# A change to a kernel

A Trainium2 kernel in Tile for eight cores. Each change is traced through the code before it is run; then its result is given, and at the end why.

## The inputs

From the reference program:

~~~python
kernel_name = 'mk_adj_ffn_d2_adj_r2_eb4aef'
~~~

The reference program's inputs, by name, type and shape, before any split over the cores:

~~~text
x: bfloat16 [8192, 128]
adj: bfloat16 [8192, 8192]
L0_gnn_W: bfloat16 [128, 128]
L0_ffn_gate_w: bfloat16 [128, 8]
L0_ffn_gate_b: bfloat16 [8]
L0_ffn_W1: bfloat16 [8, 128, 256]
L0_ffn_b1: bfloat16 [8, 256]
L0_ffn_W2: bfloat16 [8, 256, 128]
L0_ffn_b2: bfloat16 [8, 128]
L1_gnn_weight: bfloat16 [256, 128]
L1_gnn_bias: bfloat16 [128]
L1_ffn_Wg: bfloat16 [128, 8]
L1_ffn_bg: bfloat16 [8]
L1_ffn_W1: bfloat16 [8, 128, 256]
L1_ffn_b1: bfloat16 [8, 256]
L1_ffn_W2: bfloat16 [8, 256, 128]
L1_ffn_b2: bfloat16 [8, 128]
~~~

## The kernel

This version passes the check below.

~~~python
import concourse.bass as bass
import concourse.tile as tile
from concourse import mybir
BF = mybir.dt.bfloat16
F32 = mybir.dt.float32
ALU = mybir.AluOpType
ACTF = mybir.ActivationFunctionType
ET = mybir.EngineType
AXX = mybir.AxisListType.X
GROUPS = [list(range(8))]
P = 128
NT = 8
NR = 8
EPS = 1e-5
AB = 20
STAGES = [(t, 0, 4) for t in range(6)] + [(6, 0, 2), (6, 2, 2), (7, 0, 2), (7, 2, 2)]
def input_shard_spec():
    return {"adj": (("core_a", "core_b", "hbm"), None)}
def kernel(tc, ins, outs):
    nc = tc.nc
    x, adj, out = ins["x"], ins["adj"], outs[0]
    PE, DVE, ACT, POOL = nc.tensor, nc.vector, nc.scalar, nc.gpsimd
    with (
        tc.sbuf_pool(name="const", bufs=1) as cp,
        tc.sbuf_pool(name="keep", bufs=1) as kp,
        tc.psum_pool(name="acc", bufs=2) as accp,
        tc.psum_pool(name="ph", bufs=3) as php,
        tc.psum_pool(name="py", bufs=2) as pyp,
        tc.psum_pool(name="misc", bufs=1) as mp,
        tc.sbuf_pool(name="small", bufs=2) as sp,
        tc.manual_schedule(engines={ET.PE, ET.DVE, ET.Activation, ET.Pool, ET.SP}),
    ):
        adjT = kp.tile([P, NT, 32, P], F32, name="adjT")
        adjv = adjT[:].bitcast(BF).rearrange("p t b (m q) -> p t b m q", q=2)
        xown = kp.tile([P, NT, P], BF, name="xown")
        xcur = kp.tile([P, NT, P], F32, name="xcur")
        xs = kp.tile([P, NR, NT, P], BF, name="xs")
        yall = xs
        ymine = kp.tile([P, NT, P], BF, name="ymine")
        dis = kp.tile([P, NT], F32, name="dis")
        oall = adjT[:, 0, :, :].bitcast(BF).rearrange("p b m -> p (b m)").rearrange(
            "p (r i d) -> p r i d", r=NR, i=NT)
        omine = ymine
        r0 = nc.sync.partition_id() * 1024
        nc.sync.dma_start(out=xown[:].rearrange("p (g q) d -> p g (q d)", q=2),
                          in_=x[bass.ds(r0, 1024), :].rearrange("(g p q) d -> p g (q d)", p=P, q=2))
        idf = cp.tile([P, P], F32, name="idf")
        idb = cp.tile([P, P], BF, name="idb")
        POOL.memset(idf[:], 0.0)
        POOL.affine_select(out=idf[:], in_=idf[:], compare_op=ALU.not_equal, fill=1.0,
                           base=0, pattern=[[-1, P]], channel_multiplier=1)
        mhalf = cp.tile([P, 8], F32, name="mhalf")
        POOL.memset(mhalf[:], -0.5)
        onec = cp.tile([P, 1], BF, name="onec")
        DVE.memset(onec[:], 1.0)
        ones1 = cp.tile([1, P], BF, name="ones1")
        DVE.memset(ones1[:], 1.0)
        def rstd(dst, var):
            n = var.shape[1]
            POOL.tensor_scalar(dst, var, EPS, None, ALU.add)
            POOL.tensor_tensor(dst, dst, mhalf[:, 0:n], ALU.pow)
        def ln_tile(mv, i, src):
            bn_one(mv, i, src)()
        def bn_one(mv, i, src):
            st = sp.tile([P, 6], F32, name="bnst", bufs=4)
            DVE.bn_stats(st[:], src)
            return lambda: DVE.bn_aggr(mv[:, i, :], st[:])
        def ln_pair(mv, i, srcs):
            for f in [bn_one(mv, i + n, srcs[n]) for n in range(2)]:
                f()
            rstd(mv[:, i:i + 2, 1], mv[:, i:i + 2, 1])
        w0T = cp.tile([P, P], BF, name="w0T")
        w1g = cp.tile([P, 2, P], BF, name="w1g")
        biasg = cp.tile([1, P], BF, name="biasg")
        W1_0 = cp.tile([P, 8, 256], BF, name="W1_0")
        W2_0 = cp.tile([P, 8, 256], BF, name="W2_0")
        wv = xs[:, :, 0:4, :].rearrange("p g j d -> p g (j d)")
        W1 = [W1_0[:], wv[:, :, 0:256]]
        W2 = [W2_0[:], wv[:, :, 256:512]]
        GB = [cp.tile([P, 8], F32, name=f"GB_{l}") for l in range(2)]
        B1 = [cp.tile([P, 16], F32, name=f"B1_{l}") for l in range(2)]
        B2 = [cp.tile([8, P], BF, name=f"B2_{l}") for l in range(2)]
        zrow = cp.tile([1, 512], BF, name="zrow")
        names = [("L0_ffn_gate_w", "L0_ffn_gate_b", "L0_ffn_W1", "L0_ffn_b1", "L0_ffn_W2", "L0_ffn_b2"),
                 ("L1_ffn_Wg", "L1_ffn_bg", "L1_ffn_W1", "L1_ffn_b1", "L1_ffn_W2", "L1_ffn_b2")]
        raww = cp.tile([P, P], BF, name="raww")
        rawg = [cp.tile([P, 8], BF, name=f"rawg{l}") for l in range(2)]
        rawgb = [cp.tile([1, 8], BF, name=f"rawgb{l}") for l in range(2)]
        rawb = [cp.tile([16, P], BF, name=f"rawb{l}") for l in range(2)]
        dn = cp.tile([P, NT], F32, name="dn")
        cwd = nc.dram_tensor("cw_rows", [2, 2, 8, 512], BF)
        def small_loads():
            yield raww[:], ins["L0_gnn_W"][:, :]
            yield w1g[:], ins["L1_gnn_weight"].rearrange("(t p) f -> p t f", p=P)
            yield biasg[:], ins["L1_gnn_bias"].rearrange("(o f) -> o f", o=1)
            for l in range(2):
                g, gb, a, b, c, d = names[l]
                yield rawg[l][:], ins[g][:, :]
                yield rawgb[l][:], ins[gb].rearrange("(o f) -> o f", o=1)
                yield rawb[l][:], ins[b].rearrange("e (t p) -> (e t) p", p=P)
                yield B2[l][:], ins[d][:, :]
        smalls = small_loads()
        def load_small(n):
            for _ in range(n):
                nxt = next(smalls, None)
                if nxt is not None:
                    nc.sync.dma_start(out=nxt[0], in_=nxt[1])
        def prep_small():
            pw = php.tile([P, P], BF, name="pw", tag="ph")
            PE.transpose(pw[:, 0:P], raww[:], idb[:])
            ACT.copy(w0T[:], pw[:, 0:P])
            yield
            for l in range(2):
                pg = php.tile([P, 8], F32, name="pg", tag="ph")
                PE.matmul(pg[:], lhsT=ones1[:], rhs=rawgb[l][:], start=True, stop=True)
                ACT.copy(GB[l][:], pg[:])
                yield
                pb = php.tile([P, 16], BF, name="pb", tag="ph")
                PE.transpose(pb[:, 0:16], rawb[l][:], idb[0:16, 0:16])
                ACT.copy(B1[l][:], pb[:, 0:16])
                yield
        def load_weights(l, q):
            q.dma_start(out=W1[l], in_=ins[names[l][2]].rearrange("e d h -> d e h"))
            for t in range(2):
                q.dma_start(out=W2[l][:, :, t * P:(t + 1) * P],
                                  in_=ins[names[l][4]].rearrange("e (t p) d -> t p e d", p=P)[t])
        acc = [accp.tile([P, 512], F32, name=f"acc0_{h}", tag="acc") for h in range(2)]
        with (
            tc.sbuf_pool(name="stage", bufs=4) as stp,
            tc.sbuf_pool(name="pha", bufs=1) as pa,
        ):
            junk = pa.tile([P, 2, AB * 32], BF, name="junk")
            colall = pa.tile([P, len(STAGES), 8], F32, name="colall")
            rsA = pa.tile([P, NT, 4], F32, name="rsA")
            adjr = adj.rearrange("(t u m) (a j) -> t u a m j", u=4, m=32, a=4)
            stages = {}
            def load(t):
                for u in range(4):
                    st = stp.tile([P, 2048], BF, name="st")
                    nc.sync.dma_start(out=st[:], in_=adjr[t, u])
                    stages[t, u] = st
            def flip(t, u):
                st = stages.pop((t, u))
                DVE.transpose(adjT[:, t, :, 32 * u:32 * u + 32],
                              st[:].bitcast(F32).rearrange("p (r b k) -> p b r k", r=2, k=16))
                ACT.activation(junk[:], st[:].rearrange("p (r f) -> p r f", r=2)[:, :, 0:AB * 32],
                               ACTF.Copy, accum_out=rsA[:, t, u:u + 1])
            def slots(s):
                t, u0, nu = STAGES[s]
                return [(4 * t + u, q, xs[:, 4 * (t % 2) + u, 2 * (t // 2) + q, :])
                        for u in range(u0, u0 + nu) for q in range(2)]
            fill = []
            def drain(cols, least=0, h=None):
                least = cols - least
                n = 0
                while n < len(fill) and cols > 0:
                    if h is None or fill[n][2] == h:
                        c, f, _ = fill.pop(n)
                        f()
                        cols -= c
                    else:
                        n += 1
                if cols > least:
                    pw = php.tile([P, 512], F32, name="pwarm", tag="ph")
                while cols > least:
                    PE.matmul(pw[:], lhsT=idb[:], rhs=adjv[:, 0, 0:4, :, 0], start=True, stop=True)
                    cols -= 512
            def old_new(s):
                t, u0, nu = STAGES[s]
                c0, w = 32 * u0, 32 * nu
                def piece(b, q, xsl):
                    def f():
                        PE.matmul(acc[t // 4][:, (t % 4) * P + c0:(t % 4) * P + c0 + w], lhsT=xsl,
                                  rhs=adjv[:, t, b, c0:c0 + w, q], start=False, stop=False)
                    return f
                for j in sorted(scaled):
                    for sl in slots(j):
                        fill.append((w, piece(*sl), t // 4))
            scaled, summed = set(), set()
            def new_k(s):
                t, u0, nu = STAGES[max(summed)]
                end = 32 * (u0 + nu)
                full = t + 1 if end == P else t
                def piece(h, b, q, xsl, last):
                    a, z = 4 * h, min(4 * h + 4, full)
                    part = end if full == t and t // 4 == h else 0
                    def f():
                        if z > a:
                            PE.matmul(acc[h][:, 0:(z - a) * P], lhsT=xsl, rhs=adjv[:, a:z, b, :, q],
                                      start=False, stop=last)
                        if part:
                            o = (t % 4) * P
                            PE.matmul(acc[h][:, o:o + end], lhsT=xsl, rhs=adjv[:, t, b, 0:end, q],
                                      start=False, stop=False)
                    c = max(z - a, 0) * P + part
                    if c:
                        fill.append((c, f, h))
                sl = slots(s)
                for n, (b, q, xsl) in enumerate(sl):
                    for h in range(2):
                        piece(h, b, q, xsl, s == len(STAGES) - 1 and n == len(sl) - 1)
                scaled.add(s)
            ccm = tc.collective(replica_groups=GROUPS, shared_outs=[colall[:], xs[:]], sems=len(STAGES) + 1)
            cc = ccm.__enter__()
            sems = cc.sems
            load(0)
            load(1)
            DVE.memset(zrow[:], 0.0)
            for h in range(2):
                PE.matmul(acc[h][:], lhsT=zrow[:, 0:P], rhs=zrow[:], start=True, stop=False)
            warm = sp.tile([P, 1], F32, name="warm")
            ACT.activation(warm[:], mhalf[:, 0:1], ACTF.Gelu)
            mv0 = sp.tile([P, NT, 2], F32, name="mv0")
            for h in range(2):
                for f in [bn_one(mv0, i, xown[:, i, :]) for i in range(4 * h, 4 * h + 4)]:
                    f()
                rstd(mv0[:, 4 * h:4 * h + 4, 1], mv0[:, 4 * h:4 * h + 4, 1])
            flip(0, 0)
            for i in range(NT):
                DVE.tensor_scalar(ymine[:, i, :], xown[:, i, :], mv0[:, i, 0:1], mv0[:, i, 1:2],
                                  ALU.subtract, ALU.mult)
            incx = cc.remote_dma_broadcast_einops(xs[:], ymine[:], remote_sem=sems[-1],
                                                  repeat="R (g k) t d -> S (R k) g t d", sizes={"g": 8})
            flip(0, 1)
            selw = cp.tile([P, 32], F32, name="selw")
            DVE.tensor_reduce(selw[:], idf[:].rearrange("p (a m) -> p m a", a=4), AXX, ALU.add)
            gsel = cp.tile([P, 8], F32, name="gsel")
            DVE.tensor_reduce(gsel[:].rearrange("p (u q) -> p u q", q=2),
                              idf[:].rearrange("p (u k q) -> p u q k", u=4, q=2), AXX, ALU.add)
            ksel = cp.tile([P, 16], F32, name="ksel")
            DVE.tensor_reduce(ksel[:], idf[:].rearrange("p (u k q) -> p k u q", u=4, q=2),
                              mybir.AxisListType.XY, ALU.add)
            DVE.tensor_copy(idb[:], idf[:])
            pds, pscs, incs = {}, {}, {}
            def ev_sum(s):
                t, u0, nu = STAGES[s]
                a, z = 32 * u0, 32 * (u0 + nu)
                pd = pds[s] = php.tile([P, 1], F32, name="pd", tag="ph")
                for b in range(AB, 32):
                    for q in range(2):
                        PE.matmul(pd[a:z], lhsT=adjv[:, t, b, a:z, q], rhs=onec[:],
                                  start=(b == AB and q == 0), stop=False)
                for u in range(u0, u0 + nu):
                    PE.matmul(pd[32 * u:32 * u + 32], lhsT=selw[:], rhs=rsA[:, t, u:u + 1],
                              start=False, stop=True, tile_position=(0, 32 * u))
                old_new(s)
                summed.add(s)
            def ev_deg(s):
                t, u0, nu = STAGES[s]
                a, z = 32 * u0, 32 * (u0 + nu)
                deg = sp.tile([P, 1], F32, name="deg")
                ACT.copy(deg[a:z], pds[s][a:z])
                POOL.tensor_tensor(dn[a:z, t:t + 1], deg[a:z], mhalf[a:z, 0:1], ALU.pow)
                gd = gds[s] = sp.tile([P, 8], F32, name="gd")
                POOL.tensor_scalar(gd[a:z], gsel[a:z], dn[a:z, t:t + 1], None, ALU.mult)
            gds = {}
            def ev_psc(s):
                t, u0, nu = STAGES[s]
                a, z = 32 * u0, 32 * (u0 + nu)
                psc = pscs[s] = pyp.tile([16, 8], F32, name="psc", tag="py")
                PE.matmul(psc[:, 0:2 * nu], lhsT=ksel[a:z], rhs=gds[s][a:z, 2 * u0:2 * (u0 + nu)], start=True, stop=True)
            def ev_row(s):
                n = 2 * STAGES[s][2]
                row = sp.tile([16, 8], F32, name="row")
                ACT.copy(row[:, 0:n], pscs[s][:, 0:n])
                incs[s] = cc.remote_dma_broadcast_einops(colall[:, s, 0:n], row[:, 0:n], remote_sem=sems[s],
                                                         repeat="R k c -> S (R k) c")
            def ev_wait(s):
                if s == 0:
                    cc.wait_inc(sems[-1], incx, acquire=[xs[:]])
                cc.wait_inc(sems[s], incs[s], acquire=[colall[:, s, 0:2 * STAGES[s][2]]])
            def ev_scale(s):
                for n, (b, q, xsl) in enumerate(slots(s)):
                    c = colall[:, s, n:n + 1]
                    if s < 6 and n >= 6:
                        POOL.tensor_scalar(xsl, xsl, c, None, ALU.mult)
                    else:
                        DVE.tensor_scalar(xsl, xsl, c, None, ALU.mult)
                new_k(s)
            def ev_dis(t):
                h0 = 64 * (t % 2)
                pdis = pyp.tile([P, 2], F32, name="pdis", tag="py")
                for q in range(2):
                    PE.matmul(pdis[h0:h0 + 64, q:q + 1],
                              lhsT=idf[:].rearrange("p (k q) -> p q k", q=2)[:, q, :], rhs=dn[:, t:t + 1],
                              start=True, stop=True)
                ACT.copy(dis[h0:h0 + 64, 2 * (t // 2):2 * (t // 2) + 2], pdis[h0:h0 + 64, :])
            prep = prep_small()
            order = [(t, u) for t in range(NT) for u in range(4)]
            end = {s: 4 * t + u0 + nu - 1 for s, (t, u0, nu) in enumerate(STAGES)}
            LS = len(STAGES) - 1
            for n, (t, u) in enumerate(order):
                if u == 0:
                    if t + 2 < NT:
                        load(t + 2)
                    if t:
                        load_small(3)
                if n >= 2:
                    flip(t, u)
                for s in range(LS, -1, -1):
                    for f, d in ((ev_sum, 0), (ev_deg, 0), (ev_psc, 1), (ev_row, 1), (ev_wait, 3), (ev_scale, 4)):
                        if n == end[s] + d:
                            f(s)
                if u == 3 and t >= 1:
                    ev_dis(t - 1)
                if n >= 21:
                    next(prep, None)
                ends = n in end.values()
                drain((1700 if ends else 2700) if n >= 16 else 2000, 1200 if n >= 12 else 0)
            s = LS
            drain(2000, 0, 0)
            ev_psc(s)
            ev_row(s)
            ev_wait(s - 1)
            ev_scale(s - 1)
            ev_dis(NT - 1)
            load_weights(0, nc.scalar)
            left = 4800
            for h in range(2):
                n = min(left, sum(c for c, _, hh in fill if hh == h))
                drain(n, 0, h)
                left -= n
            ev_wait(s)
            ev_scale(s)
            drain(10 ** 9, 0, 0)
            ccm.__exit__(None, None, None)
        with (
            tc.sbuf_pool(name="hid", bufs=11) as hp,
            tc.sbuf_pool(name="cwb", bufs=4) as cbp,
            tc.sbuf_pool(name="work", bufs=2) as wk,
        ):
            class Half:
                pass
            def run(fs):
                for f in fs:
                    f()
            def unpermute(half, a):
                aggT = wk.tile([P, 512], BF, name="aggT")
                ACT.copy(aggT[:].rearrange("d (g q p) -> d g q p", g=2, q=2),
                         a[half][:].rearrange("d (g p q) -> d g q p", g=2, q=2))
                return aggT
            def norm_in(half, upd):
                S = Half()
                S.half, S.h, S.cb, S.xf, S.weighted = half, {}, {}, [], set()
                S.nd = 4
                mv = sp.tile([P, 4, 2], F32, name="mv")
                def step1(i):
                    upd(i)
                    upd(i + 1)
                def step2(i):
                    ln_pair(mv, i, [xcur[:, half * 4 + i + n, :] for n in range(2)])
                def xf(i, eng):
                    x_ = wk.tile([P, P], F32, name="xf", bufs=4)
                    eng.tensor_scalar(x_[:], xcur[:, half * 4 + i, :], mv[:, i, 0:1], mv[:, i, 1:2],
                                      ALU.subtract, ALU.mult)
                    S.xf.append(x_)
                S.upd = [lambda i=i: step1(i) for i in (0, 2)]
                S.ln = [lambda i=i: step2(i) for i in (0, 2)]
                S.xfs = lambda *engs: [xf(i, e) for i, e in enumerate(engs)]
                return S
            def norm_T(S, now=True):
                pt = php.tile([P, 4, P], F32, name="ptn", tag="ph")
                for i in range(4):
                    PE.transpose(pt[:, i, :], S.xf[i][:], idf[:])
                S.xb = wk.tile([P, 512], BF, name="xnT")
                S.xlo = wk.tile([P, 512], BF, name="xlo", bufs=1)
                ACT.copy(S.xb[:], pt[:].rearrange("p a b -> p (a b)"))
                S.low = lambda: DVE.tensor_tensor(S.xlo[:], pt[:].rearrange("p a b -> p (a b)"), S.xb[:], ALU.subtract)
                if now:
                    S.low()
            def bc(ap):
                return ap.unsqueeze(2).broadcast_to([P, 4, 8])
            def logits(l, S):
                S.pl = mp.tile([P, 4, 8], F32, name="pl", tag="misc")
                for i in range(4):
                    for n, t in enumerate((S.xb, S.xlo)):
                        PE.matmul(S.pl[:, i, :], lhsT=t[:, i * P:(i + 1) * P], rhs=rawg[l][:], start=(n == 0), stop=(n == 1))
            def route1(l, S):
                logits(l, S)
                lg = S.lg = sp.tile([P, 4, 8], F32, name="lg")
                top = sp.tile([P, 4, 8], F32, name="top")
                S.m = sp.tile([P, 4, 8], F32, name="m")
                DVE.tensor_tensor(lg[:], S.pl[:], GB[l][:].unsqueeze(1).broadcast_to([P, 4, 8]), ALU.add)
                for i in range(4):
                    DVE.max(top[:, i, :], lg[:, i, :])
                if l == 0:
                    S.sh = sp.tile([P, 4, 8], F32, name="sh")
                    DVE.tensor_tensor(S.sh[:], lg[:], bc(top[:, :, 0]), ALU.subtract)
                DVE.tensor_tensor(S.m[:], lg[:], bc(top[:, :, 1]), ALU.is_ge)
                S.cw = S.m
                S.cwb = sp.tile([P, 4, 8], BF, name="cwb")
                if l:
                    DVE.tensor_copy(S.cwb[:], S.m[:])
            def route2(S):
                sh, m = S.sh, S.m
                th = sp.tile([P, 4, 8], F32, name="th")
                ex = sp.tile([P, 4, 8], F32, name="ex")
                ssum = sp.tile([P, 4], F32, name="ssum")
                rsum = sp.tile([P, 4], F32, name="rsum")
                S.cw = sp.tile([P, 4, 8], F32, name="cw")
                ACT.activation(th[:], sh[:], ACTF.Tanh, scale=0.5)
                DVE.tensor_scalar(sh[:], th[:], -1.0, 1.0, ALU.mult, ALU.add)
                DVE.reciprocal(sh[:], sh[:])
                DVE.scalar_tensor_tensor(ex[:], th[:], 1.0, sh[:], ALU.add, ALU.mult)
                DVE.tensor_reduce(ssum[:], ex[:], AXX, ALU.add)
                DVE.tensor_tensor(m[:], m[:], ex[:], ALU.mult)
                DVE.reciprocal(rsum[:], ssum[:])
                DVE.tensor_tensor(S.cw[:], m[:], bc(rsum[:]), ALU.mult)
                DVE.tensor_tensor(S.cwb[:], m[:], bc(rsum[:]), ALU.mult)
            def rows(l, S, copy):
                pc = mp.tile([8, 512], BF, name="pc", tag="misc")
                for i in range(4):
                    PE.transpose(pc[:, i * P:(i + 1) * P], S.cwb[:, i, :], idb[:])
                S.cwT = sp.tile([8, 512], BF, name="cwT")
                copy(S.cwT[:], pc[:])
            def spread(l, S):
                nc.sync.dma_start(out=cwd[l, S.half], in_=S.cwT[:])
                for e in range(S.nd, 8, 2):
                    t = cbp.tile([P, 2, 512], BF, name="cb")
                    nc.sync.dma_start(out=t[:], in_=cwd[l, S.half][e:e + 2, :].unsqueeze(0).broadcast_to([P, 2, 512]))
                    S.cb[e], S.cb[e + 1] = t[:, 0, :], t[:, 1, :]
            def mm1(l, S, u, warm):
                e, hh = u // 2, u % 2
                if hh == 0:
                    S.h[e] = hp.tile([P, 2, 512], BF, name="hT")
                ph = php.tile([P, 512], F32, name="ph", tag="ph")
                if warm:
                    PE.matmul(ph[:, 0:256], lhsT=idb[:], rhs=adjv[:, 4:6, 0, :, 0], start=True, stop=True)
                PE.matmul(ph[:], lhsT=W1[l][:, e, hh * P:(hh + 1) * P], rhs=S.xb[:], start=True, stop=True)
                ACT.activation(S.h[e][:, hh, :], ph[:], ACTF.Gelu, bias=B1[l][:, u:u + 1])
            def direct(l, S, e):
                py = pyp.tile([P, 4, P], F32, name="pyd", tag="py")
                for i in range(4):
                    for hh in range(2):
                        PE.matmul(py[:, i, :], lhsT=S.h[e][:, hh, i * P:(i + 1) * P],
                                  rhs=W2[l][:, e, hh * P:(hh + 1) * P], start=(hh == 0), stop=(hh == 1))
                for i in range(4):
                    ii = S.half * 4 + i
                    DVE.scalar_tensor_tensor(xcur[:, ii, :], py[:, i, :], S.cw[:, i, e:e + 1], xcur[:, ii, :],
                                             ALU.mult, ALU.add)
            def weight(S, e, c=slice(0, 2)):
                h = S.h[e]
                DVE.tensor_tensor(h[:, c, :], h[:, c, :], S.cb[e].unsqueeze(1).broadcast_to([P, c.stop - c.start, 512]),
                                  ALU.mult)
            def before(S, e):
                weight(S, e)
                S.weighted.add(e)
            def scaled(l, S, e):
                h = S.h[e]
                cuts = (slice(0, 1), slice(1, 2)) if e == 7 else (slice(0, 2),)
                if e == S.nd:
                    S.py = pyp.tile([P, 4, P], F32, name="py", tag="py")
                    PE.matmul(S.py[:].rearrange("p a b -> p (a b)"), lhsT=zrow[:, 0:P], rhs=zrow[:], start=True, stop=False)
                    for i in range(4):
                        PE.matmul(S.py[:, i, :], lhsT=S.cwT[:, i * P:(i + 1) * P], rhs=B2[l][:], start=False, stop=False)
                for c in cuts:
                    if e not in S.weighted:
                        weight(S, e, c)
                    for i in range(4):
                        for hh in range(c.start, c.stop):
                            PE.matmul(S.py[:, i, :], lhsT=h[:, hh, i * P:(i + 1) * P],
                                      rhs=W2[l][:, e, hh * P:(hh + 1) * P], start=False,
                                      stop=(e == 7 and i == 3 and hh == 1))
            def add_py(S, i, to):
                ii = 4 * S.half + i
                DVE.tensor_tensor(to[:, ii:ii + 2, :], S.py[:, i:i + 2, :], xcur[:, ii:ii + 2, :], ALU.add)
            def expert(l, S, e):
                (direct if e < S.nd else scaled)(l, S, e)
            def layer(l, S0, S1, steps, warm):
                for u in range(34):
                    if u < 32:
                        mm1(l, (S0, S1)[u // 16], u % 16, u in warm)
                    for v, f in steps:
                        if v == u:
                            f()
            def experts(l, S, units):
                return [(u, lambda e=e: expert(l, S, e)) for e, u in enumerate(units)]
            cc0, waits = [], []
            def upd0(half, po):
                def f(i):
                    ii = half * 4 + i
                    DVE.scalar_tensor_tensor(xcur[:, ii, :], po[:, i, :], dis[:, ii:ii + 1], xown[:, ii, :],
                                             ALU.mult, ALU.add)
                return f
            def start0(half, aggT):
                po = pyp.tile([P, 4, P], F32, name="po", tag="py")
                for i in range(4):
                    PE.matmul(po[:, i, :], lhsT=aggT[:, i * P:(i + 1) * P], rhs=w0T[:], start=True, stop=True)
                return norm_in(half, upd0(half, po))
            def open0():
                ccm = tc.collective(replica_groups=GROUPS, shared_outs=[xs[:]], sems=4)
                cc0.extend([ccm, ccm.__enter__()])
            def norm_y(S, i):
                if i == 0:
                    S.mvy = sp.tile([P, 4, 2], F32, name="mvy")
                add_py(S, i, xcur)
                ln_pair(S.mvy, i, [xcur[:, S.half * 4 + i + n, :] for n in range(2)])
            def send_y(S, i):
                i0 = S.half * 4 + i
                for n in range(2):
                    DVE.tensor_scalar(ymine[:, i0 + n, :], xcur[:, i0 + n, :], S.mvy[:, i + n, 0:1],
                                      S.mvy[:, i + n, 1:2], ALU.subtract, ALU.mult)
                cc = cc0[1]
                yv, sem = yall[:, :, i0:i0 + 2, :], cc.sems[i0 // 2]
                inc = cc.remote_dma_broadcast_einops(yv, ymine[:, i0:i0 + 2, :], sizes={"g": 8},
                                                     remote_sem=sem, repeat="R (g k) i d -> S (R k) g i d")
                waits.append(lambda: cc.wait_inc(sem, inc, acquire=[yv]))
            def finish_y(S):
                for f in (norm_y, send_y):
                    for i in (0, 2):
                        f(S, i)
            S0 = start0(0, unpermute(0, acc))
            for a, b in zip(S0.upd, S0.ln):
                a()
                b()
            S0.xfs(DVE, DVE, DVE, DVE)
            drain(5600)
            norm_T(S0)
            drain(1100)
            agg1 = []
            S1 = Half()
            def epi1():
                S1.__dict__.update(start0(1, agg1.pop()).__dict__)
                run(S1.upd)
            def epi1b():
                run(S1.ln)
                S1.xfs(POOL, POOL, POOL, POOL)
            acc1 = [accp.tile([P, 512], F32, name=f"acc1_{h}", tag="acc") for h in range(2)]
            def gnn1(kh, h):
                for jp in (4 * kh, 4 * kh + 2):
                    for g in range(8):
                        for j in (jp, jp + 1):
                            PE.matmul(acc1[h][:], lhsT=yall[:, g, j, :],
                                      rhs=adjv[:, 4 * h:4 * h + 4, 8 * (j // 2) + g, :, j % 2],
                                      start=(kh == 0 and g == 0 and j == 0),
                                      stop=(kh == 1 and g == 7 and j == 7))
                            yield
            first = gnn1(0, 0)
            def begin():
                run(waits)
                del waits[:]
            def some0(n):
                for _ in range(n):
                    next(first, None)
            def turn():
                epi1()
                for e in range(4, 7):
                    before(S0, e)
                    expert(0, S0, e)
                expert(0, S0, 7)
                run(S1.ln)
                norm_y(S0, 0)
                norm_y(S0, 2)
                S1.xfs(DVE, DVE, DVE, DVE)
                open0()
                send_y(S0, 0)
                send_y(S0, 2)
                norm_T(S1)
            S0.nd = 2
            steps = [(u, lambda: drain(650)) for u in range(12)] + [
                (1, lambda: route1(0, S0)),
                (2, lambda: route2(S0)),
                (5, lambda: rows(0, S0, ACT.copy)),
                (5, lambda: spread(0, S0)),
                (12, lambda: (drain(10 ** 9), agg1.append(unpermute(1, acc)))),
            ] + experts(0, S0, [6, 8, 13, 14]) + [
                (15, turn),
                (19, lambda: route1(0, S1)),
                (22, lambda: route2(S1)),
                (25, lambda: rows(0, S1, ACT.copy)),
                (25, lambda: spread(0, S1)),
                (22, begin),
            ] + [(u, lambda: some0(1)) for u in range(22, 32)] + experts(0, S1, [26, 27, 28, 30])
            for e in range(4, 8):
                steps += [(32, lambda: some0(3)), (32, lambda e=e: expert(0, S1, e))]
            steps.append((33, lambda: finish_y(S1)))
            layer(0, S0, S1, steps, ())
            y1T = []
            def own_T(half):
                pt = mp.tile([P, 512], BF, name="pty", tag="misc")
                for i in range(4):
                    PE.transpose(pt[:, i * P:(i + 1) * P], ymine[:, half * 4 + i, :], idb[:])
                yTk = xown[:, 4 * half:4 * half + 4, :].rearrange("p i d -> p (i d)")
                ACT.copy(yTk, pt[:])
                y1T.append(yTk)
            own_T(0)
            some0(100)
            begin()
            cc0[0].__exit__(None, None, None)
            own_T(1)
            for _ in gnn1(0, 1):
                pass
            load_weights(1, nc.sync)
            for _ in gnn1(1, 0):
                pass
            ccm = tc.collective(replica_groups=GROUPS, shared_outs=[adjT[:, 0, :, :]], sems=4)
            cc = ccm.__enter__()
            sems = cc.sems
            ov = out.rearrange("(r g p q) d -> g p r (q d)", r=NR, g=4, q=2)
            def project(half, aggT):
                po = pyp.tile([P, 4, P], F32, name="po", tag="py")
                PE.matmul(po[:], lhsT=ones1[:], rhs=biasg[:].unsqueeze(1).broadcast_to([1, 4, P]), start=True, stop=False)
                for i in range(4):
                    PE.matmul(po[:, i, :], lhsT=y1T[half][:, i * P:(i + 1) * P], rhs=w1g[:, 0, :], start=False, stop=False)
                    PE.matmul(po[:, i, :], lhsT=aggT[:, i * P:(i + 1) * P], rhs=w1g[:, 1, :], start=False, stop=(i == 3))
                def f(i):
                    ii = half * 4 + i
                    DVE.scalar_tensor_tensor(xcur[:, ii, :], po[:, i, :], 0.0, xcur[:, ii, :], ALU.max, ALU.add)
                S = norm_in(half, f)
                for a, b in zip(S.upd, S.ln):
                    a()
                    b()
                return S
            rest = gnn1(1, 1)
            def some(n):
                for _ in range(n):
                    next(rest, None)
            def out_add(S):
                for i in (0, 2):
                    add_py(S, i, ymine)
            def send_out(S):
                w = []
                for i in (0, 2):
                    i0 = S.half * 4 + i
                    o, sem = oall[:, :, i0:i0 + 2, :], sems[i0 // 2]
                    inc = cc.remote_dma_broadcast_einops(o, ymine[:, i0:i0 + 2, :], remote_sem=sem,
                                                         repeat="R p i d -> S p R i d")
                    w.append((o, sem, inc, i0 // 2))
                for o, sem, inc, c in w:
                    cc.wait_inc(sem, inc, acquire=[o])
                    nc.sync.dma_start(out=ov[c], in_=oall[:, :, 2 * c:2 * c + 2, :].rearrange("p r q d -> p r (q d)"))
            aggT = unpermute(0, acc1)
            some(3)
            T0 = project(0, aggT)
            T0.xfs(DVE, DVE, DVE, DVE)
            some(13)
            T0.nd = 0
            norm_T(T0)
            some(5)
            route1(1, T0)
            some(4)
            rows(1, T0, DVE.tensor_copy)
            spread(1, T0)
            some(100)
            agg1.append(unpermute(1, acc1))
            T1 = Half()
            def epi2():
                T1.__dict__.update(project(1, agg1.pop()).__dict__)
                T1.nd = 2
                T1.xfs(DVE, DVE, DVE, DVE)
            steps = [
                (2, epi2),
                (2, lambda: before(T0, 0)),
                (8, lambda: norm_T(T1)),
                (13, lambda: route1(1, T1)),
                (15, lambda: rows(1, T1, DVE.tensor_copy)),
                (15, lambda: spread(1, T1)),
            ] + experts(1, T0, [9, 10, 11, 13, 14, 16, 17, 18]) + [
                (18, lambda: out_add(T0)),
                (20, lambda: send_out(T0)),
            ] + experts(1, T1, [20, 22, 24, 25, 27, 29, 31, 32]) + [(33, lambda: (out_add(T1), send_out(T1)))]
            layer(1, T0, T1, steps, set(range(6)))
            ccm.__exit__(None, None, None)
~~~

## The check

Each version is built for the chip and then run in the instruction-level simulator with its race detector on. The run must end, and the outputs must be finite and agree with the reference within bounds. A version can fail by a data race, a semaphore race, a deadlock, NaN or inf, wrong values, a read of memory that it has not written, or a refusal by the build. The simulator fills memory that was never written with NaN and refuses most reads of bytes that still belong to an earlier tile. Tile gives a tile its slot at its first write; tiles of one tag take their slots in the order in which the code first writes them, while other ready work may be reordered; a deadlock over slots is found when the kernel is built. The race detector takes semaphore waits and drains, with what follows from them, as order. Queue order serves between TensorE's matmuls and transposes, except in the row-tile case below; on another engine it does not order a compute instruction's write after an earlier compute instruction's read, whatever the distance. It also counts as data races, when nothing orders them, two engines on one PSUM bank and 32-partition quadrant, reads included; two matmuls from different row tiles of one tiling mode into one bank and quadrant; and two Pool instructions in which different Q7 cores both read or both write the same 16 partitions, the cores being counted from each operand's start partition. A wait on an engine's compute instruction covers its earlier compute instructions. Most reads of SBUF or PSUM bytes last written under another tensor's name are refused, padding included.

## Change 1, to the kernel above

~~~diff
--- before.py
+++ after.py
@@ -650,14 +650,14 @@
                 T1.xfs(DVE, DVE, DVE, DVE)
             steps = [
                 (2, epi2),
-                (2, lambda: before(T0, 0)),
-                (8, lambda: norm_T(T1)),
-                (13, lambda: route1(1, T1)),
-                (15, lambda: rows(1, T1, DVE.tensor_copy)),
-                (15, lambda: spread(1, T1)),
-            ] + experts(1, T0, [9, 10, 11, 13, 14, 16, 17, 18]) + [
-                (18, lambda: out_add(T0)),
-                (20, lambda: send_out(T0)),
-            ] + experts(1, T1, [20, 22, 24, 25, 27, 29, 31, 32]) + [(33, lambda: (out_add(T1), send_out(T1)))]
+                (2, lambda: (before(T0, 0), before(T0, 1))),
+                (9, lambda: norm_T(T1)),
+                (15, lambda: route1(1, T1)),
+                (17, lambda: rows(1, T1, DVE.tensor_copy)),
+                (17, lambda: spread(1, T1)),
+            ] + experts(1, T0, [12, 13, 14, 15, 17, 18, 19, 20]) + [
+                (20, lambda: out_add(T0)),
+                (22, lambda: send_out(T0)),
+            ] + experts(1, T1, [22, 23, 25, 27, 29, 31, 32, 33]) + [(33, lambda: (out_add(T1), send_out(T1)))]
             layer(1, T0, T1, steps, set(range(6)))
             ccm.__exit__(None, None, None)
~~~

### Trace

1. The diff, hunk by hunk, all in the layer 1 `steps` list.
   - `(2, lambda: before(T0, 0))` becomes `(2, lambda: (before(T0, 0), before(T0, 1)))`: touches `T0.h[0]`, `T0.h[1]` (pool `hid`, tag `hT`, 11 slots), `T0.cb[0]`, `T0.cb[1]`, the set `T0.weighted`.
   - `norm_T(T1)` moves from 8 to 9: a `ph` PSUM slot, `xnT`, `xlo`.
   - `route1(1, T1)` moves from 13 to 15: the `misc` bank, `lg`, `top`, `m`, `cwb`.
   - `rows` and `spread` for T1 move from 15 to 17: the `misc` bank, `cwT`, `cwd[1, 1]`, `cb` tiles (4 slots).
   - T0's experts move from 9, 10, 11, 13, 14, 16, 17, 18 to 12, 13, 14, 15, 17, 18, 19, 20: `T0.py`, tag `py`, `hT` releases.
   - `out_add(T0)` moves from 18 to 20 and `send_out(T0)` from 20 to 22: `ymine`, `sems[0]`, `sems[1]`.
   - T1's experts move from 20, 22, 24, 25, 27, 29, 31, 32 to 22, 23, 25, 27, 29, 31, 32, 33.

2. `hT` slots under the later experts. `mm1` runs `if hh == 0: S.h[e] = hp.tile(...)`, so layer 1's k-th hidden tile is first written at u = 2k. With 11 slots, tile 11 (T1, e=3) is written at u=22 and needs tile 0 free. T0's expert 0 is at 12. Tile 12 at u=24 needs tile 1, whose expert is at 13; tile 13 at 26 needs the one at 14; tile 14 at 28 the one at 15; tile 15 at 30 the one at 17. Tiles 0 to 10 reuse slots of layer 0, whose last experts were emitted before `layer(1, ...)`. Every release is emitted ahead of the write that needs it, so no slot cycle arises here.

3. `cb` slots. `spread(1, T0)` runs before the layer with `T0.nd = 0`, filling four tiles for the pairs (0,1), (2,3), (4,5), (6,7). `spread(1, T1)` with `nd = 2` wants three more at step 17. The first needs pair (0,1) read, by the two `before` calls at 2. The second needs experts 2 and 3, at 14 and 15. The third needs experts 4 and 5, at 17 and 18, so the sync queue waits on DVE work emitted slightly later. Does that DVE work wait on this queue? Experts 4 and 5 read T0's `cb` tiles, loaded earlier on sync, and their `h` tiles from ACT. T1's first use of its third pair, e=6, is at 32. There is no cycle.

4. PSUM tag `py`, two slots. `po` from `epi2` at 2 is released by T1's update on DVE. `T0.py` opens at 12 and is last read by `out_add(T0)` at 20. T1's `pyd` tiles come at 22 and 23, each read by its own `scalar_tensor_tensor` right away, then `T1.py` at 25. At most two live tiles are needed. The opening zero matmul of `T0.py` starts the bank once, and the later matmuls use `start=False`, which suits the Trainium skill's PSUM statement that a `first_mm` matmul clears bits over its whole bank in the quadrants written.

5. T1's normalisation and routing. `T1.xb` is written at 9 and first read by `mm1` at u=16. `route1` at 15 reads `xb` and `xlo`, both emitted at 9. `T1.cwb` is copied at 15 and transposed at 17; `cwT` and `cb` follow. T1's direct experts 0 and 1 at 22 and 23 read `S.cw = S.m`, set at 15. The first scaled T1 expert is e=2 at 25, after `spread`. The single `misc` bank is used by `pl`, then `pc`, each read before the next in code order. The shifts are consistent.

6. Are the T0 and T1 experts late enough for their own hidden tiles? T0 e=7 needs u=14 and 15; its expert is at 20. T0 e=3 needs 6 and 7, and runs at 15. T1 e=0 needs 16 and 17, and runs at 22; e=1 needs 18 and 19, at 23; e=2 needs 20 and 21, at 25; e=7 needs 30 and 31, at 33. The `experts` list precedes the final `(33, ...)` tuple, so `out_add(T1)` comes after expert 7. Outputs keep their semaphores: T0 uses 0 and 1, T1 uses 2 and 3.

7. The new `before(T0, 1)` at step 2. The loop in `layer` is `if u < 32: mm1(...)` and then the steps with `v == u`. By hand:
   - u=0: e=0, hh=0. `h[0]` is created and `h[0][:, 0, :]` written by the Gelu.
   - u=1: e=0, hh=1. `h[0][:, 1, :]` is written.
   - u=2: `e, hh = u // 2, u % 2` gives e=1, hh=0. `h[1]` is created and only `h[1][:, 0, :]` is written. Then step 2 runs `epi2`, `before(T0, 0)` and `before(T0, 1)`.
   - u=3: e=1, hh=1. Only here does ACT write `h[1][:, 1, :]`.
   
   So `before(T0, 0)` finds a complete tile. What does `before(T0, 1)` find?

8. `before` calls `weight(S, e)` with the default `c=slice(0, 2)`. That issues `DVE.tensor_tensor(h[:, c, :], h[:, c, :], ...)` over both 512-column halves. `h[1][:, 1, :]` has had no write in this tile. Could the scheduler put u=3's Gelu first? Dependencies follow the order in which the code creates the accesses: at the DVE instruction the second half has no producer, and the later ACT write to it must wait for the DVE read and write of the same bytes. The Python order therefore fixes the unwritten read on every schedule.

9. What is in those bytes? `hid` has 11 slots and layer 0 wrote 16 `hT` tiles, so every slot has been held before. Layer 1's second tile takes a used slot, and its second half still holds an earlier layer 0 tile's Gelu output. The check refuses a read of bytes still belonging to an earlier tile. No padding or other name saves it: the half is 1024 bytes per partition inside the tile's shape.

10. What follows if the read were let through? At u=3 the Gelu overwrites `h[1][:, 1, :]` with unweighted values, while `S.weighted.add(1)` makes `scaled` skip `weight` for e=1. The second half of expert 1 would then enter `T0.py` without its routing mask, for all tokens of the half. That gives wrong values, but only after the stale read. The accesses themselves are ordered by tracked dependencies, so no race comes first.

11. Weighing. The moved steps close on slots, banks and semaphores. The added `before(T0, 1)` at step 2 is one `mm1` too early and reads half of a tile that has not been written; that is certain on every schedule and is met before the wrong mask. The forecast is a refused read of memory that still holds another tile's data.

Verdict before the run: it reads memory that it has not written, or goes out of bounds (chance of passing: 3 in 100).

### Result

The version read memory that it had not written, or went out of bounds.

~~~text
concourse.bass_interp.WorkerFailure: Worker process crashed during simulation: 1 (exit code 1), 2 (exit code 1), 3 (exit code 1), 4 (exit code 1), 5 (exit code 1), 6 (exit code 1), 7 (exit code 1), 8 (exit code 1)
Worker 1 raised RuntimeError: Attempt to read data for sbuf tensor hT_2045 (id: 215) accessed memory that's potentially conflicting with
- hT_1429 (line 425, id: 147)
(The other workers' errors are in this exception's `raised`, and on stderr.)
~~~

## Trying a fix

Steps 7 to 9 of the trace found this fault. `hT_2045` is `T0.h[1]`, whose half `[:, 1, :]` is unwritten when `before(T0, 1)` reads it at step 2; `hT_1429` is the earlier `hT` tile, likely of layer 0, whose bytes still fill that slot.

~~~diff
--- before.py
+++ after.py
@@ -651,5 +651,6 @@
             steps = [
                 (2, epi2),
-                (2, lambda: (before(T0, 0), before(T0, 1))),
+                (2, lambda: before(T0, 0)),
+                (3, lambda: before(T0, 1)),
                 (9, lambda: norm_T(T1)),
                 (15, lambda: route1(1, T1)),
~~~

`layer` calls `mm1` for u=3 before the steps of 3, so both halves of `T0.h[1]` are written before the multiply by `T0.cb[1]`, and expert 1 at 13 skips a second weighting. The pair (0,1) is still read long before `spread(1, T1)` at 17. That spread's third tile waits for experts 4 and 5, which need nothing later on the sync queue. The moved T1 experts follow their hidden tiles, the last at 33. A fault hidden by the first read remains a small risk. Chance of passing: 94 in 100.

The patched version passed the check.

The patched version passed, so `T0.h[1]` is complete at 3 and no later fault stopped the check; it was not run on a chip. The patch cures the fault without extra order. It gives up only the place of `before(T0, 1)` at 2, one unit earlier. Moving both calls to 3 would also mend it by the code, but would also move `before(T0, 0)`, whose tile is already complete at 2.

## Why change 1 failed

The rule that decides the case is the check's refusal of a read of bytes that still belong to an earlier tile. Before the change only `before(T0, 0)` stood at 2, and its tile was complete after u=1.

A chip would be harmed too, by the code: the Gelu of u=3 would overwrite the second half unweighted, while `S.weighted.add(e)` makes `scaled` skip the weighting (not run).

The trace in hindsight. Steps 7 to 9 decided it: the hand run of u=0 to 3, the emission order, and the slot's previous owner.

Recounted: layer 0 writes 16 `hT` tiles into 11 slots, and one half is 512 bf16, 1024 bytes per partition. Both figures hold. Tile 11 at u=22 against expert 0 at 12, and the T1 `cb` loads against experts 3 and 5 at 15 and 18, also hold.

Step 5 is false in one detail: `T1.xb` is not first read by `mm1` at u=16. `S.low` reads it within `norm_T` at 9, and `logits` reads it in `route1` at 15. Both follow its write, so the step's conclusion stands. Step 9 says too much where it calls the old bytes a Gelu output: in layer 0 the experts from `nd` on are multiplied in place by `weight`, so the slot may hold weighted values instead. The read is refused either way.

The patched version keeps the moved experts, `norm_T`, `route1`, `rows`, `spread`, `out_add` and `send_out` steps, so its pass supports the closings of steps 2 to 6. The wrong mask of step 10 was not reached in the failing run. By the code the patched version does not have it, since the weighting at 3 follows both Gelu writes.

To carry over. When a step that reads a whole tile is moved or added in an unrolled pipeline whose producer fills the tile in parts, check that the last part is emitted before that step, counting whether the producer of the same unit comes first.
